# A change to a kernel

A Trainium2 kernel in raw Bass. Each change is traced through the code before it is run; then its result is given, and at the end why.

## The inputs

From the reference program:

~~~python
kernel_name = 'mk_decoder_preln_d1_seqx_r4_9ad3fe'
~~~

The reference program's inputs, by name, type and shape:

~~~text
x: float32 [16, 128, 256]
ctx_1024: float32 [16, 128, 256]
L0_attn_latent_w: float32 [256, 72]
L0_attn_latent_b: float32 [72]
L0_attn_Wd_w: float32 [16, 256, 72]
L0_attn_Wd_b: float32 [16, 72]
L0_attn_out_w: float32 [1152, 256]
L0_attn_out_b: float32 [256]
L0_xattn_w: float32 [1, 1, 256]
L0_xattn_u: float32 [1, 1, 256]
L0_ffn_router_w: float32 [8, 256]
L0_ffn_w_gate: float32 [8, 512, 256]
L0_ffn_w_up: float32 [8, 512, 256]
L0_ffn_w_down: float32 [8, 256, 512]
~~~

## The kernel

This version passes the check below. Parts that the changes do not touch are left out, as marked.

~~~python
import numpy as np
import concourse.bass as bass
from concourse import mybir
from contextlib import ExitStack
B, T, C = 16, 128, 256
H, L = 16, 72
NE, F = 8, 512
GB = 4
NG = B // GB
NU = NG * 16
EPS = 1e-5
class Queue:
    def __init__(self, sem):
        self.sem, self.count, self.ops, self.met = sem, 0, [], {}
    def add(self, make, *waits, sig=True):
        need = {}
        for w in waits:
            if w is None:
                continue
            s, v = w
            need[id(s)] = (s, max(v, need.get(id(s), (s, 0))[1]))
        for s, v in need.values():
            if self.met.get(id(s), 0) < v:
                self.met[id(s)] = v
                self.ops.append(("wait", s, v))
        if sig:
            self.count += 1
        self.ops.append(("do", make, self.sem if sig else None))
        return (self.sem, self.count)
    def dma(self, make, sem, total, *waits):
        self.add(make, *waits, sig=False)
        self.ops[-1] = ("dma", make, sem)
        return (sem, total)
    def play(self, eng):
        for kind, a, b in self.ops:
            if kind == "wait":
                eng.wait_ge(a, b)
            elif kind == "dma":
                a(eng).then_inc(b, 16)
            else:
                i = a(eng)
                if b is not None:
                    i.then_inc(b, 1)
def build(nc, x, ctxin, lw, lb, wd, wdb, ow, ob, xw, xu, rw, wf, out):
# ... lines 45 to 47 left out
    ALU = mybir.AluOpType
    ACT = mybir.ActivationFunctionType
    AX = mybir.AxisListType
    ctx = ExitStack()
    with ctx:
        def sb(name, shape, dt=fp32, stack=ctx):
            return stack.enter_context(nc.sbuf_tensor(name, shape, dt))
        def sem(name):
            return ctx.enter_context(nc.semaphore(name))
        PE, DVE, SC, PL = (Queue(sem(n)) for n in ("s_pe", "s_dve", "s_act", "s_pool"))
        SP = Queue(sem("s_sp"))
        X = sb("X", [128, B, C])
        XN = sb("XN", [128, GB, C])
        EX = sb("EX", [128, GB, C])
# ... lines 62 to 68 left out
        LG = sb("LG", [128, B, NE])
        DW = sb("DW", [128, B, NE])
        with ExitStack() as s0:
            raw = sb("raw", [L, H * C], fp32, s0)
        with ExitStack() as s0:
            sb("pad24", [128, 6144], fp32, s0)
            cxa = sb("cxa", [128, 2048], fp32, s0)
        CX = cxa[:, 0:1024].rearrange("p (b c) -> p b c", b=GB)
        XT2 = [sb(f"XT2_{g}", [128, 2, 2, 512], f32r) for g in range(NG)]
        s1 = ExitStack()
        xnT = sb("xnT", [128, 2, 2, 512], f32r, s1)
        KT = [sb(f"KT{i}", [L, 2, 512], f32r, s1) for i in range(2)]
        V = [sb(f"V{i}", [128, 2, GB, L], f32r, s1) for i in range(2)]
        Vf = sb("Vf", [128, GB, L], fp32, s1)
        qT = [sb(f"qT{i}", [L, 2, 4, 512], f32r, s1) for i in range(2)]
        Wd = sb("Wd", [128, 2, 2, H, L], f32r, s1)
        Ow = sb("Ow", [L, 2, H, C], f32r, s1)
        Lw = sb("Lw", [128, 2, 2, L], f32r, s1)
        obr = sb("obr", [1, 2, C], f32r, s1)
        onr = sb("onr", [1, 128], f32r, s1)
        EB = [sb(f"EB{i}", [128, 4, 128], fp32, s1) for i in range(2)]
        PT = sb("PT", [128, 2, 512], f32r, s1)
        ZT = sb("ZT", [L, 2, 512], f32r, s1)
        maskr = sb("maskr", [128, 4, 128], f32r, s1)
        identr = sb("identr", [128, 128], f32r, s1)
        s1.close()
        WF = [sb(f"WF{i}", [128, 2, 3072], f32r) for i in range(2)]
        SG = [sb(f"SG{i}", [128, 512]) for i in range(2)]
        HF = [sb(f"HF{i}", [128, 512]) for i in range(2)]
        HR = [sb(f"HR{i}", [128, 2, 512], f32r) for i in range(3)]
        P = [ctx.enter_context(nc.psum_tensor(f"P{i}", [128, 512], fp32)) for i in range(6)]
        PO = ctx.enter_context(nc.psum_tensor("PO", [128, 2, 512], fp32))
        QB, SB, PTB, YB, TR = P[0], [P[1], P[2]], P[3], P[4], P[5]
        off = [0]
        def piece(n):
            off[0] += n
            return small[:, off[0] - n:off[0]]
        mv1 = piece(32).rearrange("p (b s) -> p b s", s=2)
        st = piece(24).rearrange("p (b s) -> p b s", s=6)
        rs1 = piece(16)
        ve = piece(16)
        tt = piece(16)
        mv2 = piece(8).rearrange("p (b s) -> p b s", s=2)
        rs2 = piece(4)
        nr = piece(4)
        mr = piece(4)
        NM = [piece(4) for _ in range(2)]
        SM = [piece(4) for _ in range(2)]
# ... lines 117 to 135 left out
        x_in = []
# ... lines 137 to 139 left out
        def load_x(g):
            x_in.append(SP.dma(lambda e: e.dma_start(X[:, GB * g:GB * g + GB, :], xv[:, GB * g:GB * g + GB, :]), s_x[g], 16))
        load_x(0)
        n_small = 0
        for dst, src in ((lbc[0:L, :], lb.rearrange("(l a) -> l a", a=1)),
                         (lbb, lb.rearrange("(a l) -> a l", a=1).broadcast_to([128, L])),
                         (wdb_s[0:L, :], wdb), (xws, xw), (xus, xu), (rwf, rw),
                         (obf[0:1, :], ob.rearrange("(a c) -> a c", a=1)), (rLw, lw)):
# ... lines 148 to 164 left out
        def rsqrt(v, y, n, *waits):
            t = DVE.add(lambda e: e.tensor_scalar(y.bitcast(i32), v.bitcast(i32), -0.5, 1597463007.0, ALU.mult, ALU.add), *waits)
            for _ in range(3):
                t = DVE.add(lambda e: e.tensor_tensor(tt[:, 0:n], y, y, ALU.mult), t)
                t = DVE.add(lambda e: e.scalar_tensor_tensor(out=tt[:, 0:n], in0=tt[:, 0:n], scalar=-0.5, in1=v, op0=ALU.mult, op1=ALU.mult), t)
                t = DVE.add(lambda e: e.scalar_tensor_tensor(out=y, in0=tt[:, 0:n], scalar=1.5, in1=y, op0=ALU.add, op1=ALU.mult), t)
            return t
        def stats(b0, mv, y, *waits):
            ts = [DVE.add(lambda e, b=b: e.bn_stats(st[:, b, :], X[:, b0 + b, :]), *waits) for b in range(GB)]
            for b in range(GB):
                t = DVE.add(lambda e, b=b: e.bn_aggr(mv[:, b, :], st[:, b, :]), ts[b])
            t = DVE.add(lambda e: e.tensor_scalar(ve[:, 0:GB], mv[:, :, 1], EPS, None, ALU.add), t)
            return rsqrt(ve[:, 0:GB], y, GB, t)
        def split(hi, lo, src, *waits):
            a = SC.add(lambda e: e.activation(hi, src, ACT.Copy), *waits)
            return a, DVE.add(lambda e: e.tensor_tensor(lo, src, hi.bitcast(fp32), ALU.subtract), a)
        def split_bias(hi, lo, src, bias, *waits):
            a = SC.add(lambda e: e.activation(hi, src, ACT.Identity, bias=bias), *waits)
            return a, DVE.add(lambda e: e.scalar_tensor_tensor(out=lo, in0=src, scalar=bias, in1=hi.bitcast(fp32),
                                                               op0=ALU.add, op1=ALU.subtract), a)
        def mm3(o, lt, rt_, start, stop, *waits, skip=False):
            for n, (a, b) in enumerate(((0, 0), (0, 1), (1, 0))):
                r = PE.add(lambda e, a=a, b=b, s=start and n == 0, z=stop and n == 2:
                           e.matmul(o, lt(a), rt_(b), start=s, stop=z, skip_group_check=skip),
                           *(waits if n == 0 else ()), sig=stop and n == 2)
            return r
        state = {"tr": [None, None], "xn": None}
        def tr_free():
            return state["tr"]
# ... lines 194 to 201 left out
        def d0_fill():
            d = []
            for k in range(2):
                d.append(PL.add(lambda e, k=k: e.tensor_scalar(D0[:, k, :], arena[:, 0:517], ew[:, k:k + 1], None, ALU.add), ew_ok, zero_ok))
            t = None
            for k in range(2):
                t = PL.add(lambda e, k=k: e.memset(D0[:, k, 0:517:129], 0.0), d[k])
            return t
        ln1 = {}
        last_q = {}
        kv = {}
        def ln1_stats(g):
            t = stats(GB * g, mv1[:, GB * g:GB * g + GB, :], rs1[:, GB * g:GB * g + GB], x_in[g])
            ln1[g] = t
        def transposed(dst, w_free):
            done = []
            for k in range(2):
                for b in range(GB):
                    p = PE.add(lambda e, b=b, k=k: e.transpose(TR[:, 128 * b:128 * b + 128], XN[:, b, 128 * k:128 * k + 128], ident[:, :]),
                               state["xn"], ident_ok, *tr_free(), sig=b == GB - 1)
                r = split(dst[:, 0, k, :], dst[:, 1, k, :], TR[:, :], p, w_free)
                state["tr"] = list(r)
                done += r
            state["xn_free"] = p
            return done
        state["xn_free"] = on_ok
        def normalise(b0, mv, y, *waits):
            for b in range(GB):
                t = PL.add(lambda e, b=b: e.tensor_scalar(XN[:, b, :], X[:, b0 + b, :], mv[:, b, 0:1], y[:, b:b + 1],
                                                          ALU.subtract, ALU.mult), state["xn_free"], *waits)
            state["xn"] = t
        def stage_a(g):
            normalise(GB * g, mv1[:, GB * g:GB * g + GB, :], rs1[:, GB * g:GB * g + GB], ln1[g])
            xt = transposed(xnT, last_q.get(g - 1))
            i = g % 2
            old = kv_free.get(g - 2, ())
            for k in range(2):
                p = mm3(QB[0:L, :], lambda a, k=k: Lw[:, a, k, :], lambda a, k=k: xnT[:, a, k, :], k == 0, k == 1,
                        *xt, *lw_ok, *state.get("qb", ()))
            kt = split_bias(KT[i][:, 0, :], KT[i][:, 1, :], QB[0:L, :], lbc[0:L, :], p, *old)
            state["qb"] = kt
            for b in range(GB):
                for k in range(2):
                    p = mm3(TR[:, L * b:L * b + L], lambda a, k=k, b=b: xnT[:, a, k, 128 * b:128 * b + 128],
                            lambda a, k=k: Lw[:, a, k, :], k == 0, k == 1, *tr_free())
            bb = lbb.unsqueeze(1).broadcast_to([128, GB, L])
            t = DVE.add(lambda e: e.tensor_tensor(Vf[:, :, :], TR[:, 0:GB * L].rearrange("p (b l) -> p b l", b=GB), bb, ALU.add),
                        p, small_in, state.get("vf_free"))
            state["tr"] = [t, None]
            v = split(V[i][:, 0], V[i][:, 1], Vf[:, :, :], t, *old)
            state["vf_free"] = v[1]
            kv[g] = (kt, v)
        kv_free = {}
        q_ok = {}
        s_read = {}
        def q_head(hg, j):
            g, h, i = hg // 4, 4 * (hg % 4) + j, hg % 2
            for k in range(2):
                p = mm3(QB[0:L, :], lambda a, k=k: Wd[:, a, k, h, :], lambda a, k=k: xnT[:, a, k, :], k == 0, k == 1,
                        *(wd_ok if k == 0 else ()), *state["qb"])
            last_q[g] = p
            r = split_bias(qT[i][:, 0, j, :], qT[i][:, 1, j, :], QB[0:L, :], wdb_s[0:L, h:h + 1], p, wdb_ok, s_read.get(4 * (hg - 2) + 3))
            state["qb"] = r
            q_ok.setdefault(hg, []).extend(r)
        ep, ev, FA, FB, FC = (arena[:, 518 * i:518 * i + 517] for i in range(5))
# ... lines 267 to 273 left out
        def fwd(a):
            return a[:, 0:516].rearrange("p (b j) -> p b j", j=129)[:, :, 0:128]
        def bwd(a):
            return a[:, 1:517].rearrange("p (b j) -> p b j", j=129)[:, :, 1:129]
        def stage_w(g, k):
            cin = ctx_in[g]
            tv = TR[:, :].rearrange("p (b j) -> p b j", j=128)
            for b in range(GB):
                p = PE.add(lambda e, b=b: e.transpose(TR[:, 128 * b:128 * b + 128], CX[:, b, 128 * k:128 * k + 128], ident[:, :]),
                           cin, ident_ok, *tr_free(), sig=b == GB - 1)
            state["cx_free"] = p
            a1 = SC.add(lambda e: e.activation(epv, tv, ACT.Exp), p, zero_ok, *ar["f"])
            a2 = SC.add(lambda e: e.activation(cuv, tv, ACT.Exp, bias=xus[:, k:k + 1]), small_in)
            d1 = DVE.add(lambda e: e.tensor_tensor(evv, tv, epv, ALU.mult), a1, a2)
            d2 = DVE.add(lambda e: e.tensor_tensor(cwv, tv, cuv, ALU.mult), a2)
            state["tr"] = [d2, a2]
            f1 = DVE.add(lambda e: e.tensor_tensor_scan(FA, D0[:, k, :], ep, 0.0, ALU.mult, ALU.add), d0_ok, a1, *ar["f"])
            f2 = DVE.add(lambda e: e.tensor_tensor_scan(FB[:, ::-1], D0[:, k, ::-1], ep[:, ::-1], 0.0, ALU.mult, ALU.add))
            g1 = DVE.add(lambda e: e.tensor_tensor_scan(FC, D0[:, k, :], ev, 0.0, ALU.mult, ALU.add), d1)
            p1 = PL.add(lambda e: e.tensor_tensor(cuv, cuv, fwd(FA), ALU.add), f1, a2, d2)
            p2 = PL.add(lambda e: e.tensor_tensor(cuv, cuv, bwd(FB), ALU.add), f2, p1)
            g2 = DVE.add(lambda e: e.tensor_tensor_scan(FA[:, ::-1], D0[:, k, ::-1], ev[:, ::-1], 0.0, ALU.mult, ALU.add), p1)
            p3 = PL.add(lambda e: e.tensor_tensor(cwv, cwv, fwd(FC), ALU.add), g1, d2)
            p4 = PL.add(lambda e: e.tensor_tensor(cwv, cwv, bwd(FA), ALU.add), g2, p3)
            last = []
            for key, src, dst, ok in (("d", cuv, WKd, p2), ("n", cwv, WKn, p4)):
                for b in range(GB):
                    p = PE.add(lambda e, b=b, src=src: e.transpose(TR[:, 128 * b:128 * b + 128], src[:, b, :], ident[:, :]),
                               ok, *tr_free(), sig=b == GB - 1)
                last.append(p)
                a = SC.add(lambda e, dst=dst: e.activation(dst[:, :, 128 * k:128 * k + 128], tv, ACT.Copy), p, wk_free[key])
                state["tr"] = [a, None]
                wk_ok[key] = a
            ar["f"] = (last[0], last[1], g2, p4)
            state["cx_free"] = last[1]
            if k == 1 and g + 1 < NG:
                ctx_in.append(SP.dma(lambda e: e.dma_start(CX, cv[:, GB * (g + 1):GB * (g + 2), :]), s_c, 16 * (g + 2),
                                     state["cx_free"]))
        exp_ok, p_ok, pt_ok, y_done, z_ok, o_done, t_done = {}, {}, {}, {}, {}, {}, {}
        def unit(n):
            return n // 16, (n % 16) // 4, n % 4
        def stage_s(n):
            g, hq, b = unit(n)
            i, S = (n // 4) % 2, SB[n % 2]
            k = KT[g % 2]
            p = PE.add(lambda e: e.matmul(S[:, :], identr[:, :], maskr[:, :, :].rearrange("p a b -> p (a b)"), start=True, stop=False,
                                          skip_group_check=True), idr_ok, mask_ok, exp_ok.get(n - 2), sig=False)
            for j in range(4):
                p = mm3(S[:, 128 * j:128 * j + 128], lambda a, j=j: qT[i][:, a, j, 128 * b:128 * b + 128],
                        lambda a: k[:, a, 128 * b:128 * b + 128], False, True, *(q_ok[n // 4] + list(kv[g][0]) if j == 0 else ()), skip=True)
            s_read[n] = p
            Sv = S[:, :].rearrange("p (h s) -> p h s", h=4)
            d = DVE.add(lambda e: e.tensor_reduce(NM[n % 2], Sv, AX.X, ALU.max, negate=True), p, exp_ok.get(n - 2))
            for j in range(4):
                a = SC.add(lambda e, j=j: e.activation(EB[n % 2][:, j, :], S[:, 128 * j:128 * j + 128], ACT.Exp, bias=NM[n % 2][:, j:j + 1],
                                                       accum_out=SM[n % 2][:, j:j + 1]), d, t_done.get(n - 2), p_ok.get(n - 2))
            exp_ok[n] = a
            d = DVE.add(lambda e: e.reciprocal(SM[n % 2], SM[n % 2]), a)
            p_ok[n] = PL.add(lambda e: e.tensor_tensor(EB[n % 2][:, :, :], EB[n % 2][:, :, :],
                                                       SM[n % 2].unsqueeze(2).broadcast_to([128, 4, 128]), ALU.mult), d)
        def stage_t(n):
            for j in range(4):
                p = PE.add(lambda e, j=j: e.transpose(PTB[:, 128 * j:128 * j + 128], EB[n % 2][:, j, :], ident[:, :]),
                           p_ok[n], ident_ok, *pt_ok.get(n - 1, ()), sig=j == 3)
            t_done[n] = p
            pt_ok[n] = split(PT[:, 0, :], PT[:, 1, :], PTB[:, :], p, y_done.get(n - 1))
        def stage_y(n):
            g, hq, b = unit(n)
            v = V[g % 2]
            y_done[n] = mm3(YB[0:L, :], lambda a: v[:, a, b, :], lambda a: PT[:, a, :], True, True,
                            *pt_ok[n], *kv[g][1], *z_ok.get(n - 1, ()))
            kv_free[g] = (s_read[n], y_done[n])
            z_ok[n] = split(ZT[:, 0, :], ZT[:, 1, :], YB[0:L, :], y_done[n], o_done.get(n - 1))
        def stage_o(n):
            g, hq, b = unit(n)
            o = PO[:, b // 2, 256 * (b % 2):256 * (b % 2) + 256]
            if hq == 0:
                for a in range(2):
                    PE.add(lambda e, a=a: e.matmul(o, onr[:, :], obr[:, a, :], start=a == 0 and b % 2 == 0, stop=False, skip_group_check=True),
                           on_ok, *ob_ok, state.get("o_free"), sig=False)
            for j in range(4):
                h = 4 * hq + j
                p = mm3(o, lambda a, j=j: ZT[:, a, 128 * j:128 * j + 128], lambda a, h=h: Ow[:, a, h, :], False, j == 3,
                        *z_ok[n], *ow_ok, skip=True)
            o_done[n] = p
        ev_ = {}
        def e_add(g):
            v = X[:, GB * g:GB * g + GB, :]
            t = DVE.add(lambda e: e.tensor_tensor(v, PO[:, :, :].rearrange("p a (b c) -> p (a b) c", b=2), v, ALU.add),
                        o_done[16 * g + 15], state["xn"])
            state["o_free"] = t
            ev_["x1"] = t
        def e_ln2(g):
            t = stats(GB * g, mv2, rs2, ev_["x1"], ev_.get("nr_free"))
            a = DVE.add(lambda e: e.tensor_scalar(nr, rs2, -1.0, None, ALU.mult), t)
            ev_["nr"] = DVE.add(lambda e: e.tensor_tensor(mr, mv2[:, :, 0], rs2, ALU.mult), t)
        def e_sig(g):
            for b in range(GB):
                a = SC.add(lambda e, b=b: e.activation(EX[:, b, :], X[:, GB * g + b, :], ACT.Exp, bias=mr[:, b:b + 1], scale=nr[:, b:b + 1]),
                           ev_["nr"], mask_ok, ev_.get("x2"))
            ev_["nr_free"] = a
            ev_["d"] = DVE.add(lambda e: e.scalar_tensor_tensor(out=EX[:, :, :].rearrange("p b c -> p (b c)"),
                                                                in0=EX[:, :, :].rearrange("p b c -> p (b c)"), scalar=1.0,
                                                                in1=WKd[:, :, :].rearrange("p b c -> p (b c)"), op0=ALU.add, op1=ALU.mult),
                               a, wk_ok["d"])
            wk_free["d"] = ev_["d"]
        def e_rec(g, b):
            r = DVE.add(lambda e: e.reciprocal(EX[:, b, :], EX[:, b, :]), ev_["d"])
            p = PL.add(lambda e: e.tensor_tensor(EX[:, b, :], EX[:, b, :], WKn[:, b, :], ALU.mult), r, wk_ok["n"])
            wk_free["n"] = p
            ev_["x2"] = PL.add(lambda e: e.tensor_tensor(X[:, GB * g + b, :], X[:, GB * g + b, :], EX[:, b, :], ALU.add), p, ev_["nr_free"])
        def e_ln3(g):
            t = stats(GB * g, mv2, rs2, ev_["x2"], ev_["nr_free"])
            normalise(GB * g, mv2, rs2, t)
        xt2_ok = {}
        def e_xt(g):
            free = [wsp for wsp in (ev_.get("raw_free"),) if wsp is not None]
            w = state["cx_free"] if g == NG - 1 else None
            xt2_ok[g] = transposed(XT2[g], w)
            for b in range(GB):
                for k in range(2):
                    p = mm3(TR[:, NE * b:NE * b + NE], lambda a, k=k, b=b: XT2[g][:, a, k, 128 * b:128 * b + 128],
                            lambda a, k=k: rwr[:, a, k, :], k == 0, k == 1, *xt2_ok[g], *rw_ok, *tr_free())
            t = DVE.add(lambda e: e.tensor_copy(LG[:, GB * g:GB * g + GB, :], TR[:, 0:GB * NE].rearrange("p (b e) -> p b e", e=NE)), p)
            state["tr"] = [t, None]
            ev_["lg"] = t
        dw_ok = {}
        def router(g):
            s = LG[:, GB * g:GB * g + GB, :]
            ab, a1, keep, key, oh1, s2, e1, e2, m8, dlt, oh2, k2, red, red2 = (rt[:, i] for i in range(14))
            def bc(a):
                return a.unsqueeze(2).broadcast_to([128, GB, NE])
            m1, i1, z1, m2, i2, z2 = (
                red[:, 0, 0:4], red[:, 1, 0:4], red[:, 2, 0:4], red[:, 3, 0:4], red2[:, 0, 0:4], red2[:, 1, 0:4])
            add = DVE.add
            def tt_(o, p, q, op, *w):
                return add(lambda e: e.tensor_tensor(o, p, q, op), *w)
            def stt(o, p, sc, q, op0, op1, *w):
                return add(lambda e: e.scalar_tensor_tensor(out=o, in0=p, scalar=sc, in1=q, op0=op0, op1=op1), *w)
            n_abs = add(lambda e: e.tensor_scalar(ab, s, -1.0, None, ALU.mult), ev_["lg"], ev_.get("router"))
            n_abs = tt_(ab, ab, s, ALU.max, n_abs)
            t = add(lambda e: e.tensor_reduce(m1, s, AX.X, ALU.max), ev_["lg"])
            ta = tt_(a1, s, bc(m1), ALU.is_lt, t)
            ta = stt(key, a1, float(NE), ios, ALU.mult, ALU.add, ta, ios_ok)
            ta = add(lambda e: e.tensor_reduce(i1, key, AX.X, ALU.min), ta)
            ta = tt_(oh1, ios, bc(i1), ALU.is_equal, ta)
            ts2 = stt(s2, oh1, -3.0e38, s, ALU.mult, ALU.add, ta)
            def gate(m, sc, oh, z, e_, *w):
                f = tt_(a1, ab, bc(m), ALU.max, *w)
                d = tt_(dlt, bc(m), s, ALU.subtract, *w)
                f = stt(keep, a1, 0.02, dlt, ALU.mult, ALU.is_ge, f, d)
                d = tt_(m8, sc, bc(m), ALU.subtract, *w)
                x_ = SC.add(lambda e: e.activation(e_, m8, ACT.Exp), d)
                f = tt_(e_, e_, keep, ALU.mult, x_, f)
                f = add(lambda e: e.tensor_reduce(z, e_, AX.X, ALU.add), f)
                return add(lambda e: e.reciprocal(z, z), f)
            z1_ok = gate(m1, s, oh1, z1, e1, t, n_abs, ta)
            t = add(lambda e: e.tensor_reduce(m2, s2, AX.X, ALU.max), ts2)
            tb = tt_(a1, s2, bc(m2), ALU.is_lt, t, z1_ok)
            tb = stt(key, a1, float(NE), ios, ALU.mult, ALU.add, tb)
            tb = add(lambda e: e.tensor_reduce(i2, key, AX.X, ALU.min), tb)
            tb = tt_(oh2, ios, bc(i2), ALU.is_equal, tb)
            z2_ok = gate(m2, s2, oh2, z2, e2, t, tb)
            c = tt_(oh1, oh1, bc(z1), ALU.mult, z1_ok, ts2)
            d = tt_(oh2, oh2, bc(z2), ALU.mult, z2_ok)
            dw_ok[g] = ev_["router"] = tt_(DW[:, GB * g:GB * g + GB, :], oh1, oh2, ALU.add, c, d)
        ios = piece(32).rearrange("p (b e) -> p b e", e=NE)
        ios_ok = DVE.add(lambda e: e.tensor_copy(ios, io.bitcast(i32)), iota_ok)
        ln1_stats(0)
        wd_ok = [SC.add(lambda e: e.activation(Wd[:, 0], rWd, ACT.Copy, scale=0.25), wd_in)]
        wd_ok.append(DVE.add(lambda e: e.scalar_tensor_tensor(out=Wd[:, 1].rearrange("p k h l -> p (k h l)"),
                                                              in0=rWd.rearrange("p k h l -> p (k h l)"), scalar=0.25,
                                                              in1=Wd[:, 0].bitcast(fp32).rearrange("p k h l -> p (k h l)"),
                                                              op0=ALU.mult, op1=ALU.subtract), wd_ok[0]))
        stage_a(0)
        zero_ok = PL.add(lambda e: e.memset(arena[:, :], 0.0), *wd_ok, *lw_ok)
        d0_ok = d0_fill()
        for j in range(4):
            q_head(0, j)
        ow_ok = list(split(Ow[:, 0], Ow[:, 1], rOw, ow_in))
        raw_done = (wd_ok[0], wd_ok[1], ow_ok[0], ow_ok[1])
        wf_in, wf_ok = {}, {}
        wfv = arena[:, 0:3072]
        def load_wf(e_):
            wf_in[e_] = SP.dma(lambda e: e.dma_start(wfv, wf[e_]), s_f, 16 * (e_ + 1),
                               *(ar["f"] if e_ == 0 else wf_ok[e_ - 1]))
        hooks = {}
        def at(n, f, *a):
            hooks.setdefault(n, []).append((f, a))
        for g in range(NG):
            at(16 * g + 9, stage_w, g, 0)
            at(16 * g + 12, stage_w, g, 1)
            if g:
                at(16 * g - 6, ln1_stats, g)
            s = 16 * (g + 1) + 2
            at(s, e_add, g)
            at(s + 1, e_ln2, g)
            at(s + 2, e_sig, g)
            for b in range(GB):
                at(s + 3 + b // 2, e_rec, g, b)
            at(s + 5, e_ln3, g)
            at(s + 6, e_xt, g)
            at(s + 7, router, g)
        at(16 * NG - 2, load_wf, 0)
        for n in range(NU + 3):
            if n < NU and n % 16 == 12 and n // 16 + 1 < NG:
                stage_a(n // 16 + 1)
            if 2 <= n < NU + 2:
                stage_t(n - 2)
            if n < NU:
                stage_s(n)
            if n >= 3:
                stage_o(n - 3)
            if n // 4 + 1 < 4 * NG and n < NU:
                q_head(n // 4 + 1, n % 4)
            if 2 <= n < NU + 2:
                stage_y(n - 2)
            for f, a in hooks.pop(n, ()):
                f(*a)
        att_done = (o_done[NU - 1], (SC.sem, SC.count), (DVE.sem, DVE.count), (PL.sem, PL.count))
        GP, UP = [P[0], P[1]], [P[2], P[3]]
        def split_wf(e_):
            i = e_ % 2
            w = ffn_last.get(e_ - 2)
            ww = (wf_in[e_], w) + (att_done if e_ < 2 else ())
            out_ = []
            for a, b in ((0, 1024), (1024, 2048), (2048, 3072)):
                h = DVE.add(lambda e, a=a, b=b: e.tensor_copy(WF[i][:, 0, a:b], wfv[:, a:b]), *ww)
                out_.append(PL.add(lambda e, a=a, b=b: e.tensor_tensor(WF[i][:, 1, a:b], wfv[:, a:b], WF[i][:, 0, a:b].bitcast(fp32), ALU.subtract), h))
            wf_ok[e_] = (h, out_[-1])
            return out_
        down_done, ffn_last = {}, {}
        wparts = {}
        wparts[0] = split_wf(0)
        units = [(e_, tc, fc) for e_ in range(NE) for tc in range(NG) for fc in range(4)]
        gu_done, g_read, h_ok, hr_free, sg_free, comb = {}, {}, {}, {}, {}, {}
        OBK = [PO, None]
        O2 = [P[4], P[5]]
        def obank(m, t):
            return (PO[:, t // 2, 256 * (t % 2):256 * (t % 2) + 256] if m % 2 == 0 else
                    O2[t // 2][:, 256 * (t % 2):256 * (t % 2) + 256])
        def up_stage(u):
            e_, tc, fc = units[u]
            w = WF[e_ % 2]
            i, r = u % 2, u % 3
            gate = w[:, :, 0:1024].rearrange("p a (k f) -> p a k f", k=2)
            up = w[:, :, 1024:2048].rearrange("p a (k f) -> p a k f", k=2)
            extra = att_done if u < 4 else ()
            for k in range(2):
                p1 = mm3(GP[i][:, :], lambda a, k=k: gate[:, a, k, 128 * fc:128 * fc + 128], lambda a, k=k: XT2[tc][:, a, k, :],
                         k == 0, k == 1, wparts[e_][0], *xt2_ok[tc], *g_read.get(u - 2, ()), *extra)
            for k in range(2):
                p2 = mm3(UP[i][:, :], lambda a, k=k: up[:, a, k, 128 * fc:128 * fc + 128], lambda a, k=k: XT2[tc][:, a, k, :],
                         k == 0, k == 1, wparts[e_][1])
            a = SC.add(lambda e: e.activation(SG[i][:, :], GP[i][:, :], ACT.Silu), p1, *g_read.get(u - 2, ()), *extra)
            d = DVE.add(lambda e: e.tensor_tensor(HF[i][:, :], SG[i][:, :], UP[i][:, :], ALU.mult), a, p2, *h_ok.get(u - 2, ()), *extra)
            g_read[u] = (a, d)
            hi = SC.add(lambda e: e.activation(HR[r][:, 0, :], HF[i][:, :], ACT.Copy), d, hr_free.get(u - 3))
            lo = DVE.add(lambda e: e.tensor_tensor(HR[r][:, 1, :], HF[i][:, :], HR[r][:, 0, :].bitcast(fp32), ALU.subtract), hi)
            h_ok[u] = (hi, lo)
        def down_stage(u):
            e_, tc, fc = units[u]
            m, i = u // 4, u % 3
            dn = WF[e_ % 2][:, :, 2048:3072].rearrange("p a (f d) -> p a f d", f=4)
            for t in range(GB):
                p = mm3(obank(m, t), lambda a, t=t: HR[i][:, a, 128 * t:128 * t + 128], lambda a: dn[:, a, fc, :],
                        fc == 0 and t % 2 == 0, fc == 3 or t == 3, *h_ok[u], wparts[e_][2], *(comb.get(m - 2, ())),
                        *((state["tr"][0], state["tr"][1], state["o_free"]) if m < 2 else ()), skip=True)
            hr_free[u] = p
            if fc == 3:
                ts = []
                for t in range(GB):
                    b = GB * tc + t
                    ts.append(DVE.add(lambda e, t=t, b=b: e.scalar_tensor_tensor(out=X[:, b, :], in0=obank(m, t), scalar=DW[:, b, e_:e_ + 1],
                                                                            in1=X[:, b, :], op0=ALU.mult, op1=ALU.add),
                                      p, dw_ok[tc], ev_["x2"], *comb.get(m - NG, ())))
                comb[m] = tuple(ts)
                if tc == NG - 1:
                    ffn_last[e_] = p
                if e_ == NE - 1:
                    ov = out.rearrange("b t c -> t b c")
                    SP.dma(lambda e: e.dma_start(ov[:, GB * tc:GB * tc + GB, :], X[:, GB * tc:GB * tc + GB, :]), s_out, 16 * (tc + 1), *ts)
        for u in range(len(units)):
            for f, a in hooks.pop(NU + 3 + u, ()):
                f(*a)
            e_, tc, fc = units[u]
            if tc == 0 and fc == 1 and e_ + 1 < NE:
                load_wf(e_ + 1)
            if tc == 1 and fc == 1 and e_ + 1 < NE:
                wparts[e_ + 1] = split_wf(e_ + 1)
            up_stage(u)
            if u > 1:
                down_stage(u - 2)
        down_stage(len(units) - 2)
        down_stage(len(units) - 1)
        SP.ops.append(("wait", s_out, 16 * NG))
        assert not hooks
        block = ctx.enter_context(nc.Block())
        @block.sync
        def _(eng):
            SP.play(eng)
        @block.tensor
        def _(eng):
            PE.play(eng)
        @block.vector
        def _(eng):
            DVE.play(eng)
        @block.scalar
        def _(eng):
            SC.play(eng)
        @block.gpsimd
        def _(eng):
            PL.play(eng)
# ... lines 587 to 605 left out
def kernel(**inputs):
    import concourse.bacc as bacc
    from concourse.bass_utils import run_bass_kernel_spmd as run
    nc = bacc.Bacc("TRN2", target_bir_lowering=False, num_devices=1)
    arrays = _lay(inputs)
    args = {n: nc.dram_tensor(n, a.shape, mybir.dt.from_np(a.dtype), kind="ExternalInput").ap() for n, a in arrays.items()}
    out = nc.dram_tensor("out", (B, T, C), mybir.dt.float32, kind="ExternalOutput").ap()
    build(nc, **args, out=out)
    r = run(nc, [arrays], core_ids=[0])
    return r.results[0]["out"]
~~~

## The check

Each version is built for the chip and then run in the instruction-level simulator with its race detector on. The run must end, and the outputs must be finite and agree with the reference within bounds. A version can fail by a data race, a semaphore race, a deadlock, NaN or inf, wrong values, a read of memory that it has not written, or a refusal by the build. The simulator fills memory that was never written with NaN and refuses most reads of bytes that still belong to an earlier tile.

## Change 1, to the kernel above

~~~diff
--- before.py
+++ after.py
@@ -71,17 +71,18 @@
         with ExitStack() as s0:
             raw = sb("raw", [L, H * C], fp32, s0)
         with ExitStack() as s0:
-            sb("pad24", [128, 6144], fp32, s0)
+            sb("pad16", [128, 4096], fp32, s0)
+            xnTb = sb("xnTb", [128, 2, 2, 512], f32r, s0)
             cxa = sb("cxa", [128, 2048], fp32, s0)
         CX = cxa[:, 0:1024].rearrange("p (b c) -> p b c", b=GB)
         XT2 = [sb(f"XT2_{g}", [128, 2, 2, 512], f32r) for g in range(NG)]
         s1 = ExitStack()
-        xnT = sb("xnT", [128, 2, 2, 512], f32r, s1)
+        xnTa = sb("xnTa", [128, 2, 2, 512], f32r, s1)
+        Wd = sb("Wd", [128, 2, 2, H, L], f32r, s1)
         KT = [sb(f"KT{i}", [L, 2, 512], f32r, s1) for i in range(2)]
         V = [sb(f"V{i}", [128, 2, GB, L], f32r, s1) for i in range(2)]
         Vf = sb("Vf", [128, GB, L], fp32, s1)
         qT = [sb(f"qT{i}", [L, 2, 4, 512], f32r, s1) for i in range(2)]
-        Wd = sb("Wd", [128, 2, 2, H, L], f32r, s1)
         Ow = sb("Ow", [L, 2, H, C], f32r, s1)
         Lw = sb("Lw", [128, 2, 2, L], f32r, s1)
         obr = sb("obr", [1, 2, C], f32r, s1)
@@ -92,6 +93,7 @@
         maskr = sb("maskr", [128, 4, 128], f32r, s1)
         identr = sb("identr", [128, 128], f32r, s1)
         s1.close()
+        xnTs = [xnTa, xnTb]
         WF = [sb(f"WF{i}", [128, 2, 3072], f32r) for i in range(2)]
         SG = [sb(f"SG{i}", [128, 512]) for i in range(2)]
         HF = [sb(f"HF{i}", [128, 512]) for i in range(2)]
@@ -165,16 +167,20 @@
         def rsqrt(v, y, n, *waits):
             t = DVE.add(lambda e: e.tensor_scalar(y.bitcast(i32), v.bitcast(i32), -0.5, 1597463007.0, ALU.mult, ALU.add), *waits)
             for _ in range(3):
+                yield
                 t = DVE.add(lambda e: e.tensor_tensor(tt[:, 0:n], y, y, ALU.mult), t)
                 t = DVE.add(lambda e: e.scalar_tensor_tensor(out=tt[:, 0:n], in0=tt[:, 0:n], scalar=-0.5, in1=v, op0=ALU.mult, op1=ALU.mult), t)
                 t = DVE.add(lambda e: e.scalar_tensor_tensor(out=y, in0=tt[:, 0:n], scalar=1.5, in1=y, op0=ALU.add, op1=ALU.mult), t)
             return t
         def stats(b0, mv, y, *waits):
-            ts = [DVE.add(lambda e, b=b: e.bn_stats(st[:, b, :], X[:, b0 + b, :]), *waits) for b in range(GB)]
+            ts = [DVE.add(lambda e, b=b: e.bn_stats(st[:, b, :], X[:, b0 + b, :]), *waits) for b in range(2)]
+            yield
+            ts += [DVE.add(lambda e, b=b: e.bn_stats(st[:, b, :], X[:, b0 + b, :]), *waits) for b in range(2, 4)]
+            yield
             for b in range(GB):
                 t = DVE.add(lambda e, b=b: e.bn_aggr(mv[:, b, :], st[:, b, :]), ts[b])
             t = DVE.add(lambda e: e.tensor_scalar(ve[:, 0:GB], mv[:, :, 1], EPS, None, ALU.add), t)
-            return rsqrt(ve[:, 0:GB], y, GB, t)
+            return (yield from rsqrt(ve[:, 0:GB], y, GB, t))
         def split(hi, lo, src, *waits):
             a = SC.add(lambda e: e.activation(hi, src, ACT.Copy), *waits)
             return a, DVE.add(lambda e: e.tensor_tensor(lo, src, hi.bitcast(fp32), ALU.subtract), a)
@@ -211,17 +217,17 @@
         last_q = {}
         kv = {}
         def ln1_stats(g):
-            t = stats(GB * g, mv1[:, GB * g:GB * g + GB, :], rs1[:, GB * g:GB * g + GB], x_in[g])
-            ln1[g] = t
-        def transposed(dst, w_free):
+            ln1[g] = yield from stats(GB * g, mv1[:, GB * g:GB * g + GB, :], rs1[:, GB * g:GB * g + GB], x_in[g])
+        def transposed(dst, w_free, *more):
             done = []
             for k in range(2):
                 for b in range(GB):
                     p = PE.add(lambda e, b=b, k=k: e.transpose(TR[:, 128 * b:128 * b + 128], XN[:, b, 128 * k:128 * k + 128], ident[:, :]),
                                state["xn"], ident_ok, *tr_free(), sig=b == GB - 1)
-                r = split(dst[:, 0, k, :], dst[:, 1, k, :], TR[:, :], p, w_free)
+                r = split(dst[:, 0, k, :], dst[:, 1, k, :], TR[:, :], p, w_free, *more)
                 state["tr"] = list(r)
                 done += r
+                yield
             state["xn_free"] = p
             return done
         state["xn_free"] = on_ok
@@ -232,7 +238,10 @@
             state["xn"] = t
         def stage_a(g):
             normalise(GB * g, mv1[:, GB * g:GB * g + GB, :], rs1[:, GB * g:GB * g + GB], ln1[g])
-            xt = transposed(xnT, last_q.get(g - 1))
+            yield
+            xnT = xnTs[g % 2]
+            xt = yield from transposed(xnT, last_q.get(g - 2))
+            xt_ok[g] = xt
             i = g % 2
             old = kv_free.get(g - 2, ())
             for k in range(2):
@@ -240,10 +249,14 @@
                         *xt, *lw_ok, *state.get("qb", ()))
             kt = split_bias(KT[i][:, 0, :], KT[i][:, 1, :], QB[0:L, :], lbc[0:L, :], p, *old)
             state["qb"] = kt
+            yield
             for b in range(GB):
+                if b == 2:
+                    yield
                 for k in range(2):
                     p = mm3(TR[:, L * b:L * b + L], lambda a, k=k, b=b: xnT[:, a, k, 128 * b:128 * b + 128],
                             lambda a, k=k: Lw[:, a, k, :], k == 0, k == 1, *tr_free())
+            yield
             bb = lbb.unsqueeze(1).broadcast_to([128, GB, L])
             t = DVE.add(lambda e: e.tensor_tensor(Vf[:, :, :], TR[:, 0:GB * L].rearrange("p (b l) -> p b l", b=GB), bb, ALU.add),
                         p, small_in, state.get("vf_free"))
@@ -252,13 +265,15 @@
             state["vf_free"] = v[1]
             kv[g] = (kt, v)
         kv_free = {}
+        xt_ok = {}
         q_ok = {}
         s_read = {}
         def q_head(hg, j):
             g, h, i = hg // 4, 4 * (hg % 4) + j, hg % 2
+            xnT = xnTs[g % 2]
             for k in range(2):
                 p = mm3(QB[0:L, :], lambda a, k=k: Wd[:, a, k, h, :], lambda a, k=k: xnT[:, a, k, :], k == 0, k == 1,
-                        *(wd_ok if k == 0 else ()), *state["qb"])
+                        *(wd_ok + xt_ok[g] if k == 0 else ()), *state["qb"])
             last_q[g] = p
             r = split_bias(qT[i][:, 0, j, :], qT[i][:, 1, j, :], QB[0:L, :], wdb_s[0:L, h:h + 1], p, wdb_ok, s_read.get(4 * (hg - 2) + 3))
             state["qb"] = r
@@ -281,20 +296,24 @@
             for b in range(GB):
                 p = PE.add(lambda e, b=b: e.transpose(TR[:, 128 * b:128 * b + 128], CX[:, b, 128 * k:128 * k + 128], ident[:, :]),
                            cin, ident_ok, *tr_free(), sig=b == GB - 1)
-            state["cx_free"] = p
+            yield
             a1 = SC.add(lambda e: e.activation(epv, tv, ACT.Exp), p, zero_ok, *ar["f"])
             a2 = SC.add(lambda e: e.activation(cuv, tv, ACT.Exp, bias=xus[:, k:k + 1]), small_in)
             d1 = DVE.add(lambda e: e.tensor_tensor(evv, tv, epv, ALU.mult), a1, a2)
             d2 = DVE.add(lambda e: e.tensor_tensor(cwv, tv, cuv, ALU.mult), a2)
             state["tr"] = [d2, a2]
+            yield
             f1 = DVE.add(lambda e: e.tensor_tensor_scan(FA, D0[:, k, :], ep, 0.0, ALU.mult, ALU.add), d0_ok, a1, *ar["f"])
             f2 = DVE.add(lambda e: e.tensor_tensor_scan(FB[:, ::-1], D0[:, k, ::-1], ep[:, ::-1], 0.0, ALU.mult, ALU.add))
+            yield
             g1 = DVE.add(lambda e: e.tensor_tensor_scan(FC, D0[:, k, :], ev, 0.0, ALU.mult, ALU.add), d1)
             p1 = PL.add(lambda e: e.tensor_tensor(cuv, cuv, fwd(FA), ALU.add), f1, a2, d2)
             p2 = PL.add(lambda e: e.tensor_tensor(cuv, cuv, bwd(FB), ALU.add), f2, p1)
             g2 = DVE.add(lambda e: e.tensor_tensor_scan(FA[:, ::-1], D0[:, k, ::-1], ev[:, ::-1], 0.0, ALU.mult, ALU.add), p1)
+            yield
             p3 = PL.add(lambda e: e.tensor_tensor(cwv, cwv, fwd(FC), ALU.add), g1, d2)
             p4 = PL.add(lambda e: e.tensor_tensor(cwv, cwv, bwd(FA), ALU.add), g2, p3)
+            yield
             last = []
             for key, src, dst, ok in (("d", cuv, WKd, p2), ("n", cwv, WKn, p4)):
                 for b in range(GB):
@@ -304,6 +323,7 @@
                 a = SC.add(lambda e, dst=dst: e.activation(dst[:, :, 128 * k:128 * k + 128], tv, ACT.Copy), p, wk_free[key])
                 state["tr"] = [a, None]
                 wk_ok[key] = a
+                yield
             ar["f"] = (last[0], last[1], g2, p4)
             state["cx_free"] = last[1]
             if k == 1 and g + 1 < NG:
@@ -364,13 +384,15 @@
             state["o_free"] = t
             ev_["x1"] = t
         def e_ln2(g):
-            t = stats(GB * g, mv2, rs2, ev_["x1"], ev_.get("nr_free"))
+            t = yield from stats(GB * g, mv2, rs2, ev_["x1"], ev_.get("nr_free"))
             a = DVE.add(lambda e: e.tensor_scalar(nr, rs2, -1.0, None, ALU.mult), t)
             ev_["nr"] = DVE.add(lambda e: e.tensor_tensor(mr, mv2[:, :, 0], rs2, ALU.mult), t)
         def e_sig(g):
             for b in range(GB):
                 a = SC.add(lambda e, b=b: e.activation(EX[:, b, :], X[:, GB * g + b, :], ACT.Exp, bias=mr[:, b:b + 1], scale=nr[:, b:b + 1]),
                            ev_["nr"], mask_ok, ev_.get("x2"))
+                if b == 1:
+                    yield
             ev_["nr_free"] = a
             ev_["d"] = DVE.add(lambda e: e.scalar_tensor_tensor(out=EX[:, :, :].rearrange("p b c -> p (b c)"),
                                                                 in0=EX[:, :, :].rearrange("p b c -> p (b c)"), scalar=1.0,
@@ -383,13 +405,14 @@
             wk_free["n"] = p
             ev_["x2"] = PL.add(lambda e: e.tensor_tensor(X[:, GB * g + b, :], X[:, GB * g + b, :], EX[:, b, :], ALU.add), p, ev_["nr_free"])
         def e_ln3(g):
-            t = stats(GB * g, mv2, rs2, ev_["x2"], ev_["nr_free"])
+            t = yield from stats(GB * g, mv2, rs2, ev_["x2"], ev_["nr_free"])
             normalise(GB * g, mv2, rs2, t)
         xt2_ok = {}
         def e_xt(g):
-            free = [wsp for wsp in (ev_.get("raw_free"),) if wsp is not None]
-            w = state["cx_free"] if g == NG - 1 else None
-            xt2_ok[g] = transposed(XT2[g], w)
+            yield
+            w = {2: last_q.get(3), 3: state["cx_free"]}.get(g)
+            xt2_ok[g] = yield from transposed(XT2[g], w, *ow_ok)
+            yield
             for b in range(GB):
                 for k in range(2):
                     p = mm3(TR[:, NE * b:NE * b + NE], lambda a, k=k, b=b: XT2[g][:, a, k, 128 * b:128 * b + 128],
@@ -413,6 +436,7 @@
             n_abs = add(lambda e: e.tensor_scalar(ab, s, -1.0, None, ALU.mult), ev_["lg"], ev_.get("router"))
             n_abs = tt_(ab, ab, s, ALU.max, n_abs)
             t = add(lambda e: e.tensor_reduce(m1, s, AX.X, ALU.max), ev_["lg"])
+            yield
             ta = tt_(a1, s, bc(m1), ALU.is_lt, t)
             ta = stt(key, a1, float(NE), ios, ALU.mult, ALU.add, ta, ios_ok)
             ta = add(lambda e: e.tensor_reduce(i1, key, AX.X, ALU.min), ta)
@@ -422,30 +446,39 @@
                 f = tt_(a1, ab, bc(m), ALU.max, *w)
                 d = tt_(dlt, bc(m), s, ALU.subtract, *w)
                 f = stt(keep, a1, 0.02, dlt, ALU.mult, ALU.is_ge, f, d)
+                yield
                 d = tt_(m8, sc, bc(m), ALU.subtract, *w)
                 x_ = SC.add(lambda e: e.activation(e_, m8, ACT.Exp), d)
+                yield
                 f = tt_(e_, e_, keep, ALU.mult, x_, f)
                 f = add(lambda e: e.tensor_reduce(z, e_, AX.X, ALU.add), f)
                 return add(lambda e: e.reciprocal(z, z), f)
-            z1_ok = gate(m1, s, oh1, z1, e1, t, n_abs, ta)
+            yield
+            z1_ok = yield from gate(m1, s, oh1, z1, e1, t, n_abs, ta)
+            yield
             t = add(lambda e: e.tensor_reduce(m2, s2, AX.X, ALU.max), ts2)
             tb = tt_(a1, s2, bc(m2), ALU.is_lt, t, z1_ok)
             tb = stt(key, a1, float(NE), ios, ALU.mult, ALU.add, tb)
             tb = add(lambda e: e.tensor_reduce(i2, key, AX.X, ALU.min), tb)
             tb = tt_(oh2, ios, bc(i2), ALU.is_equal, tb)
-            z2_ok = gate(m2, s2, oh2, z2, e2, t, tb)
+            yield
+            z2_ok = yield from gate(m2, s2, oh2, z2, e2, t, tb)
+            yield
             c = tt_(oh1, oh1, bc(z1), ALU.mult, z1_ok, ts2)
             d = tt_(oh2, oh2, bc(z2), ALU.mult, z2_ok)
             dw_ok[g] = ev_["router"] = tt_(DW[:, GB * g:GB * g + GB, :], oh1, oh2, ALU.add, c, d)
         ios = piece(32).rearrange("p (b e) -> p b e", e=NE)
         ios_ok = DVE.add(lambda e: e.tensor_copy(ios, io.bitcast(i32)), iota_ok)
-        ln1_stats(0)
+        def run_all(it):
+            for _ in it:
+                pass
+        run_all(ln1_stats(0))
         wd_ok = [SC.add(lambda e: e.activation(Wd[:, 0], rWd, ACT.Copy, scale=0.25), wd_in)]
         wd_ok.append(DVE.add(lambda e: e.scalar_tensor_tensor(out=Wd[:, 1].rearrange("p k h l -> p (k h l)"),
                                                               in0=rWd.rearrange("p k h l -> p (k h l)"), scalar=0.25,
                                                               in1=Wd[:, 0].bitcast(fp32).rearrange("p k h l -> p (k h l)"),
                                                               op0=ALU.mult, op1=ALU.subtract), wd_ok[0]))
-        stage_a(0)
+        run_all(stage_a(0))
         zero_ok = PL.add(lambda e: e.memset(arena[:, :], 0.0), *wd_ok, *lw_ok)
         d0_ok = d0_fill()
         for j in range(4):
@@ -457,68 +490,93 @@
         def load_wf(e_):
             wf_in[e_] = SP.dma(lambda e: e.dma_start(wfv, wf[e_]), s_f, 16 * (e_ + 1),
                                *(ar["f"] if e_ == 0 else wf_ok[e_ - 1]))
-        hooks = {}
-        def at(n, f, *a):
-            hooks.setdefault(n, []).append((f, a))
-        for g in range(NG):
-            at(16 * g + 9, stage_w, g, 0)
-            at(16 * g + 12, stage_w, g, 1)
+        def side(g):
+            if g + 1 < NG:
+                yield from ln1_stats(g + 1)
+                yield from stage_a(g + 1)
+                yield
             if g:
-                at(16 * g - 6, ln1_stats, g)
-            s = 16 * (g + 1) + 2
-            at(s, e_add, g)
-            at(s + 1, e_ln2, g)
-            at(s + 2, e_sig, g)
+                yield from e_second(g - 1)
+            if g < NG:
+                yield from stage_w(g, 0)
+                yield from stage_w(g, 1)
+                if g == NG - 1:
+                    load_wf(0)
+            if g:
+                if g < NG:
+                    yield from e_third(g - 1)
+                else:
+                    yield from e_third(g - 1)
+        def e_second(g):
+            yield from e_ln2(g)
+            yield
+            yield from e_sig(g)
+            yield
             for b in range(GB):
-                at(s + 3 + b // 2, e_rec, g, b)
-            at(s + 5, e_ln3, g)
-            at(s + 6, e_xt, g)
-            at(s + 7, router, g)
-        at(16 * NG - 2, load_wf, 0)
+                e_rec(g, b)
+                yield
+        def e_third(g):
+            yield from e_ln3(g)
+            while g == 2 and state["step"] < 60:
+                yield
+            yield from e_xt(g)
+            yield
+            yield from router(g)
+        ffn_last, wparts = {}, {}
+        def split_wf(e_):
+            i = e_ % 2
+            ww = (wf_in[e_], last_q[NG - 1] if e_ == 0 else att_done[0], *(att_done if e_ == 1 else ()), ffn_last.get(e_ - 2))
+            parts = []
+            for a, b in ((0, 1024), (1024, 2048), (2048, 3072)):
+                h = DVE.add(lambda e, a=a, b=b: e.tensor_copy(WF[i][:, 0, a:b], wfv[:, a:b]), *ww)
+                q = DVE if e_ == 0 else PL
+                parts.append(q.add(lambda e, a=a, b=b: e.tensor_tensor(WF[i][:, 1, a:b], wfv[:, a:b], WF[i][:, 0, a:b].bitcast(fp32), ALU.subtract), h))
+            wf_ok[e_] = (h, parts[-1])
+            return parts
+        work = iter(())
+        used = []
+        def turn(k=1):
+            for _ in range(k):
+                if next(work, 0) == 0:
+                    return
+                used[-1] += 1
         for n in range(NU + 3):
-            if n < NU and n % 16 == 12 and n // 16 + 1 < NG:
-                stage_a(n // 16 + 1)
+            state["step"] = n
+            if n in (0, 19, 35, 51):
+                assert next(work, 0) == 0, "side work is left over"
+                work = side(n // 16)
+                used.append(0)
             if 2 <= n < NU + 2:
                 stage_t(n - 2)
+            turn()
             if n < NU:
                 stage_s(n)
+            turn()
             if n >= 3:
                 stage_o(n - 3)
+            turn()
             if n // 4 + 1 < 4 * NG and n < NU:
                 q_head(n // 4 + 1, n % 4)
             if 2 <= n < NU + 2:
                 stage_y(n - 2)
-            for f, a in hooks.pop(n, ()):
-                f(*a)
+            turn()
+            if n >= 18 and (n - 2) % 16 == 0:
+                e_add((n - 2) // 16 - 1)
+            if n == 65:
+                wparts[0] = split_wf(0)
         att_done = (o_done[NU - 1], (SC.sem, SC.count), (DVE.sem, DVE.count), (PL.sem, PL.count))
         GP, UP = [P[0], P[1]], [P[2], P[3]]
-        def split_wf(e_):
-            i = e_ % 2
-            w = ffn_last.get(e_ - 2)
-            ww = (wf_in[e_], w) + (att_done if e_ < 2 else ())
-            out_ = []
-            for a, b in ((0, 1024), (1024, 2048), (2048, 3072)):
-                h = DVE.add(lambda e, a=a, b=b: e.tensor_copy(WF[i][:, 0, a:b], wfv[:, a:b]), *ww)
-                out_.append(PL.add(lambda e, a=a, b=b: e.tensor_tensor(WF[i][:, 1, a:b], wfv[:, a:b], WF[i][:, 0, a:b].bitcast(fp32), ALU.subtract), h))
-            wf_ok[e_] = (h, out_[-1])
-            return out_
-        down_done, ffn_last = {}, {}
-        wparts = {}
-        wparts[0] = split_wf(0)
         units = [(e_, tc, fc) for e_ in range(NE) for tc in range(NG) for fc in range(4)]
         gu_done, g_read, h_ok, hr_free, sg_free, comb = {}, {}, {}, {}, {}, {}
-        OBK = [PO, None]
-        O2 = [P[4], P[5]]
-        def obank(m, t):
-            return (PO[:, t // 2, 256 * (t % 2):256 * (t % 2) + 256] if m % 2 == 0 else
-                    O2[t // 2][:, 256 * (t % 2):256 * (t % 2) + 256])
+        def obank(t):
+            return PO[:, t // 2, 256 * (t % 2):256 * (t % 2) + 256]
         def up_stage(u):
             e_, tc, fc = units[u]
             w = WF[e_ % 2]
             i, r = u % 2, u % 3
             gate = w[:, :, 0:1024].rearrange("p a (k f) -> p a k f", k=2)
             up = w[:, :, 1024:2048].rearrange("p a (k f) -> p a k f", k=2)
-            extra = att_done if u < 4 else ()
+            extra = att_done if u < 3 else ()
             for k in range(2):
                 p1 = mm3(GP[i][:, :], lambda a, k=k: gate[:, a, k, 128 * fc:128 * fc + 128], lambda a, k=k: XT2[tc][:, a, k, :],
                          k == 0, k == 1, wparts[e_][0], *xt2_ok[tc], *g_read.get(u - 2, ()), *extra)
@@ -536,15 +594,14 @@
             m, i = u // 4, u % 3
             dn = WF[e_ % 2][:, :, 2048:3072].rearrange("p a (f d) -> p a f d", f=4)
             for t in range(GB):
-                p = mm3(obank(m, t), lambda a, t=t: HR[i][:, a, 128 * t:128 * t + 128], lambda a: dn[:, a, fc, :],
-                        fc == 0 and t % 2 == 0, fc == 3 or t == 3, *h_ok[u], wparts[e_][2], *(comb.get(m - 2, ())),
-                        *((state["tr"][0], state["tr"][1], state["o_free"]) if m < 2 else ()), skip=True)
+                p = mm3(obank(t), lambda a, t=t: HR[i][:, a, 128 * t:128 * t + 128], lambda a: dn[:, a, fc, :],
+                        fc == 0 and t % 2 == 0, fc == 3 or t == 3, *h_ok[u], wparts[e_][2], *comb.get(m - 1, (state["o_free"],)), skip=True)
             hr_free[u] = p
             if fc == 3:
                 ts = []
                 for t in range(GB):
                     b = GB * tc + t
-                    ts.append(DVE.add(lambda e, t=t, b=b: e.scalar_tensor_tensor(out=X[:, b, :], in0=obank(m, t), scalar=DW[:, b, e_:e_ + 1],
+                    ts.append(DVE.add(lambda e, t=t, b=b: e.scalar_tensor_tensor(out=X[:, b, :], in0=obank(t), scalar=DW[:, b, e_:e_ + 1],
                                                                             in1=X[:, b, :], op0=ALU.mult, op1=ALU.add),
                                       p, dw_ok[tc], ev_["x2"], *comb.get(m - NG, ())))
                 comb[m] = tuple(ts)
@@ -553,21 +610,25 @@
                 if e_ == NE - 1:
                     ov = out.rearrange("b t c -> t b c")
                     SP.dma(lambda e: e.dma_start(ov[:, GB * tc:GB * tc + GB, :], X[:, GB * tc:GB * tc + GB, :]), s_out, 16 * (tc + 1), *ts)
+        assert next(work, 0) == 0
+        work = side(NG)
+        used.append(0)
         for u in range(len(units)):
-            for f, a in hooks.pop(NU + 3 + u, ()):
-                f(*a)
             e_, tc, fc = units[u]
             if tc == 0 and fc == 1 and e_ + 1 < NE:
                 load_wf(e_ + 1)
             if tc == 1 and fc == 1 and e_ + 1 < NE:
                 wparts[e_ + 1] = split_wf(e_ + 1)
+            turn()
             up_stage(u)
+            turn()
             if u > 1:
                 down_stage(u - 2)
+            turn()
         down_stage(len(units) - 2)
         down_stage(len(units) - 1)
         SP.ops.append(("wait", s_out, 16 * NG))
-        assert not hooks
+        print("side turns", used)
         block = ctx.enter_context(nc.Block())
         @block.sync
         def _(eng):
~~~

### Trace

1. The diff, in order.
 - `pad24` becomes `pad16` plus `xnTb`.
 - `xnT` becomes `xnTa`; `Wd` moves directly behind it; `xnTs` is added.
 - `rsqrt`, `stats`, `ln1_stats`, `transposed`, `stage_a`, `stage_w`, `e_ln2`, `e_sig`, `e_ln3`, `e_xt` and `router` become generators.
 - `transposed` takes further waits; `q_head` waits on `xt_ok[g]`.
 - `stage_w` sets `cx_free` only at its end.
 - Hooks give way to `side(g)`, advanced by `turn()`.
 - `split_wf(0)` moves to n=65, with DVE for both halves.
 - `obank` keeps only `PO`; `P[4]`, `P[5]` leave the down stage.
 - `extra` covers u<3.

2. Left-hand aliasing in bytes per partition. `raw` is 4096×4 = 16384, at 0-16K of this region. `pad16` is 0-16K, `xnTb` is 2·2·512·4 = 8192 at 16-24K, `cxa` 24-32K. The four `XT2` tiles are 8K each, so XT2_0 and XT2_1 lie over `raw`, XT2_2 over `xnTb`, XT2_3 over `cxa`. Does `xnTb` hit `raw` while `Ow` is still split from it? No: 16K is where `raw` ends. XT2_0 and XT2_1 now wait `*ow_ok`, the two readers of `rOw`. Which tile `rWd` views is in left-out lines, but `zero_ok` waiting on `wd_ok` ties it to the arena.

3. XT2_2 over `xnTb`. Group 3 uses `xnTs[1]`. The last reader is `q_head(15, 3)`, traced at n=59, since `n // 4 + 1 < 16` stops at n=59. Could `last_q.get(3)` be stale? `while g == 2 and state["step"] < 60` holds `e_xt(2)` until n=60, so the value is final. PE matmuls complete in program order, as the Trainium skill's tensor page states, so it covers `stage_a(3)` too. For XT2_3, `state["cx_free"]` is the last transpose of `stage_w(3,1)`, later on PE than the reads of `CX`. The dict also evaluates `state["cx_free"]` for g=0; `stage_w(0)` has set it by then.

4. Right-hand aliasing. `xnTa` 0-8K, `Wd` 2·2·16·72·4 = 18432 at 8-26K, `KT` 26-34K, V from 34K, `qT` about 39.6-71.6K. WF0 is 0-24K, WF1 24-48K, SG/HF/HR 48-68K. `split_wf(0)` overwrites only `xnTa` and 16K of `Wd`. Their last readers are PE instructions up to `last_q[3]`, which it waits for. WF1 waits all of `att_done`; the SG, HF and HR slots are first written at u=0,1,2 and each chain waits `extra`. `att_done` is not evaluated for e_=0, where it would be unbound.

5. Does the double buffer of `xnT` carry its waits? `stage_a(2)` writes `xnTa` after `last_q.get(0)`; side(1) starts at n=19 and group 0's heads ended at n=11. `stage_a(3)` starts at n=35; group 1's heads ended at n=27. `kv_free[0]` must be final: `stage_y(15)` is at n=17. `kv_free[1]`: `stage_y(31)` at n=33. Both precede.

6. Turn counts, four per n. `ln1_stats` 5 yields, `stage_a` 6, one more: 12. `e_second` 5+1+1+1+4 = 12. Two `stage_w` 14. `e_third` 5+4+1+9 = 19. side(0) is 26 of 76 turns; side(1) and side(2) are 57 of 64, so 58 calls fit. side(3) reaches its while after 31 yields (n about 58), then needs some 15 turns from n=60 of 28. The asserts hold. `load_wf(0)` falls after 26 yields, near n=57, before n=65. `stage_a(1)` ends at n=3 against its first use at n=12.

7. FFN tail, three turns per u. `xt2_ok[3]` appears on call 21 (u=6); needed at u=12. `dw_ok[3]` on call 32 (u=10); needed when `down_stage(15)` runs at u=17. No missing key.

8. Can interleaving corrupt shared scratch? TR, `st`, `ve`, `tt`, `mv2`, XN and router scratch are used only inside one generator chain, and `work` is one chain at a time. QB is also used by `q_head`, but `stage_a` issues its K matmuls and `split_bias` without a yield between, then sets `state["qb"]`. `e_add` is outside: at n=18, 34, 50, 66 it waits `o_done` of units 15, 31, 47, 63, each issued that same n, and touches a group whose `normalise` is covered by `state["xn"]`. `mv2` read by Pool in `e_ln3(0)` (n about 29) is overwritten in `e_ln2(1)`, behind `e_add(1)`, which waited that `xn`. WKd is read by `e_second(g-1)` before `stage_w(g)` refills it after `wk_free`.

9. PSUM. Side work on TR = `P[5]` overlaps the FFN; GP/UP use `P[0]`-`P[3]` and the down stage now only `PO`, so no bank meets it. `PO` is reused every m: m waits `comb[m-1]`, all four DVE readers, and m=0 waits `o_free` from `e_add(3)`. Clearing: t=0 and t=2 at fc=0 clear one bank each, and t=1, t=3 then find clear bits, the idiom the Trainium skill's PSUM page allows for disjoint columns.

10. Removed waits and cycles. `state["tr"]` left the down stage together with `P[5]`. For X group 3, `normalise` reads on Pool reach the combine write through the transposes, `xt2_ok[3]`, the up matmuls and p. Each wait token names an operation already queued when it is made, so in trace order no cycle exists. `load_wf(1)` waits `wf_ok[0]`, now two DVE counts, which cover both readers of `wfv`. The DVE subtract into WF0 has SBUF operands, all starting at partition 0, and waits h.

11. Late binding: lambdas run at play. `xnT`, `i`, k and src are either frame-local and fixed or default-bound; `xnT` in each `stage_a` frame stays its own. `stats`, `rsqrt`, `transposed` and `gate` are all driven by `yield from` or `run_all`, so no call is silently dropped in the printed code.

12. Weighing: no fault survives. The riskiest new accesses are the XT2_2 write over `xnTb`, closed by the step-60 hold with `last_q.get(3)`, and the early WF0 write, closed by `last_q[NG-1]` and the move of `Wd`. A pass is forecast, with residual doubt in left-out lines.

Verdict before the run: it passes the check (chance of passing: 88 in 100).

### Result

The version passed the check.

## Why change 1 passed

A near version read memory that it had not written, or went out of bounds:

~~~text
RuntimeError: Attempt to read data for sbuf tensor xnTb (id: 20) accessed memory that's potentially conflicting with
  - XT2_2 (line 54, 
~~~

From that version to this one:

~~~diff
--- before.py
+++ after.py
@@ -518,4 +518,6 @@
         def e_third(g):
             yield from e_ln3(g)
+            while g == 2 and state["step"] < 60:
+                yield
             yield from e_xt(g)
             yield
@@ -540,4 +542,5 @@
                 used[-1] += 1
         for n in range(NU + 3):
+            state["step"] = n
             if n in (0, 19, 35, 51):
                 assert next(work, 0) == 0, "side work is left over"
~~~

The likeliest break is `e_xt(2)`, which writes `XT2_2` over the bytes of `xnTb` (both at 16K to 24K from the start of `raw`). Its wait is `w = {2: last_q.get(3), ...}`, read when the generator resumes, so it is only as good as the moment of that read. The last reader of `xnTb` is `q_head(15, 3)`, added at n=59.

Without the hold, `side(3)` gives 12 yields in `e_second`, 14 in two `stage_w`, 5 in `e_ln3`. At four turns per n from n=51, call 32 falls in the last turn of n=58 and stops at the first yield of `e_xt`. Call 33, the first turn of n=59, reads `last_q[3]` while it still names `q_head(15, 2)`, because `q_head` follows later in that step. The writes to `XT2_2` then do not wait for the last head.

The near version's message names that pair: a read of `xnTb` conflicting with `XT2_2`. The instruction is likely `q_head(15, 3)`, as the text is cut off. `while g == 2 and state["step"] < 60` with `state["step"] = n` delays the read until all heads are queued. The code gives the deciding rule: a token fetched from a dict covers only what was queued before the fetch. The message shows the overlap being refused.

On a chip. No chip run of this version is shown, and a pass in the simulator leaves that open.

The trace in hindsight. The forecast was right. Step 3 decided it: the hold until n=60 makes `last_q.get(3)` final. It did not work out that the unheld read would fall at n=59, one head too early, though step 6 supplies the 31 yields needed.

Step 6 is false in "`stage_a(1)` ends at n=3": 5 yields in `ln1_stats` and 6 in `stage_a` put its end in call 12, the last turn of n=2. The first use at n=12 is unaffected. Step 5 is off by one in "`stage_a(3)` starts at n=35": `side(2)` starts at n=35, and the 5 yields of `ln1_stats(3)` put the start of `stage_a(3)` in call 6, at n=36. Group 1's heads ended at n=27, so its conclusion stands.

Step 2 rested on left-out lines for where `rWd` and `rOw` lie. The pass settles, for the simulator, the doubt over left-out lines in step 12.

To carry over. When straight-line emission becomes interleaved generators and a buffer is laid over one still in use, compute the step at which each dict-held wait token is fetched, and check that the buffer's last reader has been queued by then.
